# Pool-engine set-up of the constant matrices (identity, its scaled copies, the folding matrix) ahead of the channel loop in the FFT-free convolution and whitening kernel

A Trainium2 kernel in raw Bass, reviewed for correctness before it was run.

## The reference

~~~python
import numpy as np
import jax
import jax.numpy as jnp
def _softmax(x, axis=-1):
    return jax.nn.softmax(x, axis=axis)
def _gelu(x):
    return jax.nn.gelu(x, approximate=True)
def _silu(x):
    return jax.nn.silu(x)
def _sigmoid(x):
    return jax.nn.sigmoid(x)
def _layernorm(x, axis=-1, eps=1e-5):
    m = jnp.mean(x, axis=axis, keepdims=True)
    v = jnp.var(x, axis=axis, keepdims=True)
    return (x - m) / jnp.sqrt(v + eps)
def _scatter_add(tgt, idx, src, axis=0):
    return tgt.at[idx].add(src)
def _segment_sum(src, seg, n):
    return jax.ops.segment_sum(src, seg, n)
kernel_name = 'mk_conv_seq_d2_conv_nhwc256_95fdbd'
def setup_inputs(seed: int = 0):
    np.random.seed(seed)
    _w = jnp.asarray
    def _rec_inputs():
        import jax
        import jax.numpy as jnp
        _gk = jax.random.key(seed)
        x = -0.0003929 + 0.9999 * jax.random.normal(jax.random.fold_in(_gk, 1), (4, 64, 256, 256), jnp.float32)
        return x
    x = _rec_inputs()
    def _L0_conv_setup():
        import jax, jax.numpy as jnp
        import numpy as np
        import math
        B, D_MODEL, EMB, ORDER, SEQ = (4, 64, 33, 64, 256)
        TARGET, FAST_PCT, SLOW_PCT = (0.01, 0.3, 1.5)
        def _pos_emb(L, emb_dim):
            t = jnp.linspace(0.0, 1.0, L)[None, :, None]
            bands = (emb_dim - 1) // 2
            t_r = jnp.linspace(0.0, L - 1.0, L)[None, :, None]
            w = 2.0 * math.pi * t_r / L
            f = jnp.linspace(0.0001, bands - 1.0, bands)[None, None]
            zc = jnp.exp(-1j * f * w)
            z = jnp.concatenate([t, zc.real, zc.imag], axis=-1)
            return (z.astype(jnp.float32), t.astype(jnp.float32))
        def _implicit_filter(z, w1, b1, w2, b2, w3, b3, wo, freq, t, deltas):
            h = jnp.sin(freq * (z @ w1 + b1))
            h = jnp.sin(freq * (h @ w2 + b2))
            h = jnp.sin(freq * (h @ w3 + b3))
            h = h @ wo
            decay = jnp.exp(-t * jnp.abs(deltas))
            return h * decay
        key = jax.random.key(seed)
        ks = jax.random.split(key, 24)
        z, _ = _pos_emb(SEQ, EMB)
        def lin(k, fan_in, fan_out):
            return jax.random.normal(k, (fan_in, fan_out), jnp.float32) / np.sqrt(fan_in)
        inp = {'x': jax.random.normal(ks[0], (B, D_MODEL, SEQ, SEQ), jnp.float32), 'z': z, 'Xw1': lin(ks[1], EMB, ORDER), 'Xb1': jax.random.normal(ks[2], (ORDER,), jnp.float32) * 0.02, 'Xw2': lin(ks[3], ORDER, ORDER), 'Xb2': jax.random.normal(ks[4], (ORDER,), jnp.float32) * 0.02, 'Xw3': lin(ks[5], ORDER, ORDER), 'Xb3': jax.random.normal(ks[6], (ORDER,), jnp.float32) * 0.02, 'Xwo': lin(ks[7], ORDER, D_MODEL), 'Xfreq': jnp.ones((1, ORDER), jnp.float32), 'Yw1': lin(ks[8], EMB, ORDER), 'Yb1': jax.random.normal(ks[9], (ORDER,), jnp.float32) * 0.02, 'Yw2': lin(ks[10], ORDER, ORDER), 'Yb2': jax.random.normal(ks[11], (ORDER,), jnp.float32) * 0.02, 'Yw3': lin(ks[12], ORDER, ORDER), 'Yb3': jax.random.normal(ks[13], (ORDER,), jnp.float32) * 0.02, 'Ywo': lin(ks[14], ORDER, D_MODEL), 'Yfreq': jnp.ones((1, ORDER), jnp.float32), 'bias': jax.random.normal(ks[15], (D_MODEL,), jnp.float32), 'L': SEQ}
        return inp
    _L0_conv_all = _L0_conv_setup()
    _L0_conv_in = {k: v for k, v in _L0_conv_all.items() if k in ('z', 'Xw1', 'Xb1', 'Xw2', 'Xb2', 'Xw3', 'Xb3', 'Xwo', 'Xfreq', 'Yw1', 'Yb1', 'Yw2', 'Yb2', 'Yw3', 'Yb3', 'Ywo', 'Yfreq', 'bias', )}
    del _L0_conv_all
    def _L1_conv_setup():
        import jax, jax.numpy as jnp
        import numpy as np
        BLOCK = 64
        EPS = 0.01
        N_ITER = 5
        STRIDE = 3
        def _isqrt_newton_schulz(A, num_iters):
            dim = A.shape[0]
            normA = jnp.linalg.norm(A)
            Y = A / normA
            I = jnp.eye(dim, dtype=A.dtype)
            Z = jnp.eye(dim, dtype=A.dtype)
            for _ in range(num_iters):
                T = 0.5 * (3.0 * I - Z @ Y)
                Y = Y @ T
                Z = T @ Z
            return Z / jnp.sqrt(normA)
        key = jax.random.key(seed)
        x = jax.random.normal(key, (32, 64, 256, 256), dtype=jnp.float32)
        return {'x': x}
    _L1_conv_all = _L1_conv_setup()
    _L1_conv_in = {k: v for k, v in _L1_conv_all.items() if k in ()}
    del _L1_conv_all
    return {
        "x": x,
        "L0_conv_z": _L0_conv_in["z"],
        "L0_conv_Xw1": _L0_conv_in["Xw1"],
        "L0_conv_Xb1": _L0_conv_in["Xb1"],
        "L0_conv_Xw2": _L0_conv_in["Xw2"],
        "L0_conv_Xb2": _L0_conv_in["Xb2"],
        "L0_conv_Xw3": _L0_conv_in["Xw3"],
        "L0_conv_Xb3": _L0_conv_in["Xb3"],
        "L0_conv_Xwo": _L0_conv_in["Xwo"],
        "L0_conv_Xfreq": _L0_conv_in["Xfreq"],
        "L0_conv_Yw1": _L0_conv_in["Yw1"],
        "L0_conv_Yb1": _L0_conv_in["Yb1"],
        "L0_conv_Yw2": _L0_conv_in["Yw2"],
        "L0_conv_Yb2": _L0_conv_in["Yb2"],
        "L0_conv_Yw3": _L0_conv_in["Yw3"],
        "L0_conv_Yb3": _L0_conv_in["Yb3"],
        "L0_conv_Ywo": _L0_conv_in["Ywo"],
        "L0_conv_Yfreq": _L0_conv_in["Yfreq"],
        "L0_conv_bias": _L0_conv_in["bias"],
    }
def reference(x, L0_conv_z, L0_conv_Xw1, L0_conv_Xb1, L0_conv_Xw2, L0_conv_Xb2, L0_conv_Xw3, L0_conv_Xb3, L0_conv_Xwo, L0_conv_Xfreq, L0_conv_Yw1, L0_conv_Yb1, L0_conv_Yw2, L0_conv_Yb2, L0_conv_Yw3, L0_conv_Yb3, L0_conv_Ywo, L0_conv_Yfreq, L0_conv_bias):
    import jax
    import jax.numpy as jnp
    def _L0_conv_ref(x, z, Xw1, Xb1, Xw2, Xb2, Xw3, Xb3, Xwo, Xfreq, Yw1, Yb1, Yw2, Yb2, Yw3, Yb3, Ywo, Yfreq, bias, L):
        import jax, jax.numpy as jnp
        import numpy as np
        import math
        B, D_MODEL, EMB, ORDER, SEQ = (4, 64, 33, 64, 256)
        TARGET, FAST_PCT, SLOW_PCT = (0.01, 0.3, 1.5)
        def _pos_emb(L, emb_dim):
            t = jnp.linspace(0.0, 1.0, L)[None, :, None]
            bands = (emb_dim - 1) // 2
            t_r = jnp.linspace(0.0, L - 1.0, L)[None, :, None]
            w = 2.0 * math.pi * t_r / L
            f = jnp.linspace(0.0001, bands - 1.0, bands)[None, None]
            zc = jnp.exp(-1j * f * w)
            z = jnp.concatenate([t, zc.real, zc.imag], axis=-1)
            return (z.astype(jnp.float32), t.astype(jnp.float32))
        def _implicit_filter(z, w1, b1, w2, b2, w3, b3, wo, freq, t, deltas):
            h = jnp.sin(freq * (z @ w1 + b1))
            h = jnp.sin(freq * (h @ w2 + b2))
            h = jnp.sin(freq * (h @ w3 + b3))
            h = h @ wo
            decay = jnp.exp(-t * jnp.abs(deltas))
            return h * decay
        d_model = x.shape[1]
        t = jnp.linspace(0.0, 1.0, L)[None, :, None].astype(jnp.float32)
        max_dec = math.log(TARGET) / FAST_PCT
        min_dec = math.log(TARGET) / SLOW_PCT
        deltas = jnp.linspace(min_dec, max_dec, d_model)[None, None].astype(jnp.float32)
        hx = _implicit_filter(z, Xw1, Xb1, Xw2, Xb2, Xw3, Xb3, Xwo, Xfreq, t, deltas)
        hy = _implicit_filter(z, Yw1, Yb1, Yw2, Yb2, Yw3, Yb3, Ywo, Yfreq, t, deltas)
        k = jnp.einsum('ijk,imk->ijmk', hx, hy)[0]
        k = jnp.transpose(k, (2, 0, 1))
        fft_size = 2 * L
        k_f = jnp.fft.rfft2(k, s=(fft_size, fft_size)) / fft_size
        u_f = jnp.fft.rfft2(x.astype(jnp.float32), s=(fft_size, fft_size))
        y = jnp.fft.irfft2(u_f * k_f, s=(fft_size, fft_size))[..., :L, :L]
        out = y + x * bias[:, None, None]
        return out.astype(x.dtype)
    def _L1_conv_ref(x):
        import jax, jax.numpy as jnp
        import numpy as np
        BLOCK = 64
        EPS = 0.01
        N_ITER = 5
        STRIDE = 3
        def _isqrt_newton_schulz(A, num_iters):
            dim = A.shape[0]
            normA = jnp.linalg.norm(A)
            Y = A / normA
            I = jnp.eye(dim, dtype=A.dtype)
            Z = jnp.eye(dim, dtype=A.dtype)
            for _ in range(num_iters):
                T = 0.5 * (3.0 * I - Z @ Y)
                Y = Y @ T
                Z = T @ Z
            return Z / jnp.sqrt(normA)
        N, C, H, W = x.shape
        B = BLOCK
        x1 = jnp.transpose(x, (1, 0, 2, 3)).reshape(B, -1)
        x1_s = x1[:, ::STRIDE ** 2]
        mean1 = jnp.mean(x1_s, axis=-1, keepdims=True)
        xc = x1 - mean1
        cov = x1_s @ x1_s.T / x1_s.shape[1] + EPS * jnp.eye(B, dtype=x.dtype)
        deconv = _isqrt_newton_schulz(cov, N_ITER)
        out = deconv @ xc
        out = jnp.transpose(out.reshape(C, N, H, W), (1, 0, 2, 3))
        return out
    def _gn(v, G=32, eps=1e-5):
        B_, H_, W_, C_ = v.shape
        g = v.reshape(B_, H_, W_, G, C_ // G)
        m = jnp.mean(g, axis=(1, 2, 4), keepdims=True)
        s = jnp.var(g, axis=(1, 2, 4), keepdims=True)
        return ((g - m) / jnp.sqrt(s + eps)).reshape(v.shape)
    def _ln_c(v, eps=1e-6):
        m = jnp.mean(v, axis=-1, keepdims=True)
        s = jnp.var(v, axis=-1, keepdims=True)
        return (v - m) / jnp.sqrt(s + eps)
    def _ln_t(v, eps=1e-5):
        m = jnp.mean(v, axis=-1, keepdims=True)
        s = jnp.var(v, axis=-1, keepdims=True)
        return (v - m) / jnp.sqrt(s + eps)
    def _to_tokens(v):
        B_, H_, W_, C_ = v.shape
        return v.reshape(B_, H_ * W_, C_)
    def _from_tokens(t, like):
        return t.reshape(like.shape)
    x = _L0_conv_ref(x, L0_conv_z, L0_conv_Xw1, L0_conv_Xb1, L0_conv_Xw2, L0_conv_Xb2, L0_conv_Xw3, L0_conv_Xb3, L0_conv_Xwo, L0_conv_Xfreq, L0_conv_Yw1, L0_conv_Yb1, L0_conv_Yw2, L0_conv_Yb2, L0_conv_Yw3, L0_conv_Yb3, L0_conv_Ywo, L0_conv_Yfreq, L0_conv_bias, 256)
    x = _L1_conv_ref(x)
    return x
_drawn_inputs = setup_inputs
def setup_inputs(seed=0):
    import zlib
    import numpy as np
    out = dict(_drawn_inputs(seed))
    spreads = {'L0_conv_Xfreq': (1.0, 0.6), 'L0_conv_Yfreq': (1.0, 0.6)}
    factors = {'L0_conv_z': 3.814,
     'L0_conv_Xw1': 3.858,
     'L0_conv_Xb1': 8.0,
     'L0_conv_Xw2': 3.776,
     'L0_conv_Xb2': 8.0,
     'L0_conv_Xw3': 3.671,
     'L0_conv_Xb3': 8.0,
     'L0_conv_Xwo': 3.584,
     'L0_conv_Yw1': 3.619,
     'L0_conv_Yb1': 8.0,
     'L0_conv_Yw2': 3.422,
     'L0_conv_Yb2': 8.0,
     'L0_conv_Yw3': 3.61,
     'L0_conv_Yb3': 8.0,
     'L0_conv_Ywo': 3.562}
    for name, (base, spread) in spreads.items():
        noise = np.random.default_rng([zlib.crc32(name.encode()), seed]).standard_normal(out[name].shape)
        drawn = base * np.exp(spread * noise) if base else spread * noise
        out[name] = jnp.asarray(drawn.astype(out[name].dtype))
    for name, factor in factors.items():
        out[name] = (out[name] * factor).astype(out[name].dtype)
    return out
~~~

## The kernel before

This version failed with a data race:

~~~text
RaceCondition: Serialization hazard (Pool instruction with Q7 core 4 reading SBUF partitions 64-79 then Pool instruction with Q7 core 0 reading SBUF partitions 64-79): the earlier instruction is Pool instruction #20 and engine Pool is only synchronized with Pool instructions through #18 when the current instruction issues; two Q7 cores both reading, or both writing, the same 16 SBUF partitions at the same time can corrupt data and hang the Pool engine (seen on trn2 hardware). Make the Pool engine wait for the earlier instruction's completion before it issues the current one.
Earlier instruction:
I-889 :  PL TensorScalarPtr out=[dt.float32@ident_eps_set:[[128, 128], [1, 128]]] in=[dt.float32@ident_set:[[128, 128], [1, 128]], 0.01] op0=AluOpType.mult reverse0=False op1=AluOpType.bypass reverse1=False apply_transpose=False is_tensor_scalar_addr=False is_scalar_tensor_tensor=False is_tensor_tensor_scan=False negate_second_output=False 
Current instruction:
I-891 :  PL TensorCopy out=[dt.float32@twice_set+8192:[[128, 64], [1, 64]]] in=[dt.float32@ident_set+8256:[[128, 64], [1, 64]]] 
~~~

~~~python
import math
from contextlib import ExitStack
import concourse.bass as bass
from concourse import mybir
F32 = mybir.dt.float32
F32R = mybir.dt.float32r
I32 = mybir.dt.int32
ALU = mybir.AluOpType
ACT = mybir.ActivationFunctionType
AX_X = mybir.AxisListType.X
P = 128
B, C, S = 4, 64, 256
EMB, ORDER = 33, 64
HB = S // P
IMG = HB * S
STRIDE = 9
GROUPS = -(-S // STRIDE)
N_SAMPLES = -(-(B * S * S) // STRIDE)
EPS = 0.01
N_ITER = 5
PAIRS = B // 2
GLEN = S + P
MAGIC = 1.5 * 2.0 ** 23
TWO_PI = 2 * math.pi
PI_HI = 6.28125
PI_MID = math.floor((TWO_PI - PI_HI) * 2.0 ** 21) / 2.0 ** 21
PI_LO = TWO_PI - PI_HI - PI_MID
PI_BELOW = 3.1415925
MIN_DEC = -math.log(0.01) / 1.5
MAX_DEC = -math.log(0.01) / 0.3
UNROLL = 4
X_SLOTS = 4
TROWS = 4
TILES = PAIRS * (P // TROWS)
T_SLOTS = 16
O_SLOTS = 4
UNITS = 2
def conv_whiten(nc, x, first, hidden, columns, bias, out):
    g_dram = nc.dram_tensor("filters", [2 * C, GLEN], F32, kind="Internal").ap()
    y_dram = nc.dram_tensor("convolved", [C, P, B * IMG], F32, kind="Internal").ap()
    with ExitStack() as ctx:
        def sb(name, shape, dt=F32):
            return ctx.enter_context(nc.sbuf_tensor(name, shape, dt))
        def sem(name):
            return ctx.enter_context(nc.semaphore(name))
        XW, YW, PW = B * IMG, B * IMG, B * HB * GROUPS * STRIDE
        ZPAIRS, ZW = B * HB * GROUPS // 2, 2 * C + 1
        z_cols = ZPAIRS * ZW
        arena_cols = X_SLOTS * XW + 2 * YW + 2 * PW + z_cols
        arena = sb("arena", [P, arena_cols])
        at = 0
        x_sb = [arena[:, at + k * XW:at + (k + 1) * XW] for k in range(X_SLOTS)]
        at += X_SLOTS * XW
        y_sb = [arena[:, at + k * YW:at + (k + 1) * YW] for k in range(2)]
        at += 2 * YW
        masked = [arena[:, at + k * PW:at + (k + 1) * PW].rearrange("p (i w) -> p i w", i=B * HB)
                  for k in range(2)]
        at += 2 * PW
        z_sb = arena[:, at:at + z_cols].rearrange("p (r m) -> p r m", m=ZW)
        mask_scratch = [arena[:, at + k * YW:at + (k + 1) * YW] for k in range(3)]
        TW = TROWS * IMG
        t_in = [arena[:, k * TW:(k + 1) * TW] for k in range(at // TW)]
        filter_space, block_space, mask = (sb(n, [P, TW]) for n in ("filter_space", "block_space", "mask"))
        t_in += [filter_space[:, :], block_space[:, :], mask[:, :]]
        t_in += [sb(f"t_in_own{k}", [P, TW])[:, :] for k in range(2)]
        early = len(t_in)
        t_out = [arena[:, at + k * TW:at + (k + 1) * TW] for k in range(O_SLOTS)]
        t_in += [arena[:, at + k * TW:at + (k + 1) * TW] for k in range(O_SLOTS, z_cols // TW)]
        assert len(t_in) == T_SLOTS
        assert TW == B * HB * S
        hankel = [block_space[:, k * 2 * S:(k + 1) * 2 * S].rearrange("p (f n) -> p f n", f=2)
                  for k in range(2)]
        t_hi = [sb(f"t_hi{k}", [P, 2, S], F32R) for k in range(2)]
        t_lo = [sb(f"t_lo{k}", [P, 2, S], F32R) for k in range(2)]
        t_f32 = [sb(f"t_f32{k}", [P, 2, P]) for k in range(2)]
        x_hi = [sb(f"x_hi{k}", [P, B, S], F32R) for k in range(2)]
        x_lo = [sb(f"x_lo{k}", [P, B, S], F32R) for k in range(2)]
        v_hi = [sb(f"v_hi{k}", [P, 2, S], F32R) for k in range(2)]
        v_lo = [sb(f"v_lo{k}", [P, 2, S], F32R) for k in range(2)]
        v_f32 = [sb(f"v_f32{k}", [P, 2, S]) for k in range(2)]
        bias_sb = sb("bias_sb", [P, C])
        first_sb = block_space[0:EMB, 4 * S:4 * S + 2 * ORDER + S]
        w_sb = block_space[:, 6 * S:6 * S + 3 * P].rearrange("p (l n) -> p l n", l=3)
        col = sb("col", [P, 4])
        arg, turns, hid, pos_f, pos, decay = (filter_space[:, k * S:(k + 1) * S] for k in range(6))
        pos_i = pos_f.bitcast(I32)
        chan_i, chan = sb("chan_i", [P, 1], I32), sb("chan", [P, 1])
        rate = sb("rate", [P, 1])
        filt = filter_space[:, 6 * S:6 * S + GLEN]
        ident, ident15, ident_eps = (sb(n, [P, P]) for n in ("ident", "ident15", "ident_eps"))
        halves, twice, sums = sb("halves", [P, P]), sb("twice", [P, P]), sb("sums", [P, C + 1])
        cov = sb("cov", [P, P])
        ym = [sb(f"ym{k}", [P, P]) for k in range(2)]
        zm = [sb(f"zm{k}", [P, P]) for k in range(2)]
        rest = at + z_cols // TW * TW
        assert rest + 3 * P <= arena_cols
        sq, tm, dmat = (arena[:, rest + k * P:rest + (k + 1) * P] for k in range(3))
        small = sb("small", [P, 8])
        ps = ctx.enter_context(nc.psum_tensor("ps", [P, 8, S * 2], F32))
        ps_v = [ps[:, 2 * k:2 * k + 2, :] for k in range(2)]
        ps_y = [ps[:, 4 + 2 * k:6 + 2 * k, :] for k in range(2)]
        params_loaded, bias_loaded, w_zeroed = sem("params_loaded"), sem("bias_loaded"), sem("w_zeroed")
        pool_step, ident_ready = sem("pool_step"), sem("ident_ready")
        index_ready, mask_ready = sem("index_ready"), sem("mask_ready")
        pos_ready, f_mm, f_dve, f_sin = sem("pos_ready"), sem("f_mm"), sem("f_dve"), sem("f_sin")
        filt_zeroed, rate_ready = sem("filt_zeroed"), sem("rate_ready")
        decay_ready, filt_ready, filt_stored = sem("decay_ready"), sem("filt_ready"), sem("filt_stored")
        x_loaded = [sem(f"x_loaded{k}") for k in range(X_SLOTS)]
        hankel_loaded = [sem(f"hankel_loaded{k}") for k in range(2)]
        flipped, t_lo_done = sem("flipped"), sem("t_lo_done")
        x_hi_done, x_lo_done = sem("x_hi_done"), sem("x_lo_done")
        v_mm, v_hi_done, v_lo_done = sem("v_mm"), sem("v_hi_done"), sem("v_lo_done")
        y_mm, y_done, masked_done, z_done = sem("y_mm"), sem("y_done"), sem("masked_done"), sem("z_done")
        y_stored = [sem(f"y_stored{k}") for k in range(2)]
        cov_mm, n_mm, n_dve, n_act = sem("cov_mm"), sem("n_mm"), sem("n_dve"), sem("n_act")
        z_last_done = sem("z_last_done")
        sums_ready, d_ready = sem("sums_ready"), sem("d_ready")
        t_loaded = [sem(f"t_loaded{k}") for k in range(T_SLOTS)]
        t_mm = [sem(f"t_mm{u}") for u in range(UNITS)]
        t_act, t_dve = sem("t_act"), sem("t_dve")
        t_stored = [sem(f"t_stored{k}") for k in range(O_SLOTS)]
        def channels(eng, step):
            n = C // UNROLL
            for cc in range(UNROLL):
                step(0, cc)
            with eng.Fori(1, n - 1) as i:
                for cc in range(UNROLL):
                    step(i, cc)
            for cc in range(UNROLL):
                step(n - 1, cc)
        def wait(eng, s, value):
            if not isinstance(value, int) or value > 0:
                eng.wait_ge(s, value)
        def channel(i, cc):
            return i * UNROLL + cc
        def known(i, c):
            return not isinstance(i, int) or 0 <= c < C
        def stored_before(t, k):
            return (t - k % O_SLOTS) * (32 // O_SLOTS)
        def tile_loop(eng, step):
            bodies = TILES // T_SLOTS
            for k in range(T_SLOTS):
                step(k, k, 0)
            with eng.Fori(1, bodies - 1) as j:
                for k in range(T_SLOTS):
                    step(j * T_SLOTS + k, k, j)
            for t in range((bodies - 1) * T_SLOTS, TILES):
                step(t, t % T_SLOTS, t // T_SLOTS)
        def bank(k, u):
            return (k % 2) * 4 + 2 * u
        last_slot = (C - 1) % 2
        per_pair = B * HB // PAIRS
        def masked_pair(pair):
            return masked[last_slot][:, pair * per_pair:(pair + 1) * per_pair, 0:S]
        def y_pair(pair):
            return y_sb[last_slot].rearrange("p (i w) -> p i w", w=S)[:, pair * per_pair:(pair + 1) * per_pair, :]
        def mask_pair(pair):
            return mask[:].rearrange("p (i w) -> p i w", w=S)[:, pair * per_pair:(pair + 1) * per_pair, :]
        def row_block_0(slot):
            return x_sb[slot].rearrange("p (b h w) -> p b h w", b=B, h=HB)[:, :, 0, :]
        def z_of(c):
            return z_sb[:, :, 0:2 * C].rearrange("p r (j c) -> p r j c", j=2)[:, :, :, c]
        block = ctx.enter_context(nc.Block())
        @block.sync
        def _(sp):
            sp.dma_start(first_sb, first).then_inc(params_loaded, 16)
            sp.dma_start(col[:], columns).then_inc(params_loaded, 16)
            sp.wait_ge(w_zeroed, 1)
            for k in range(2):
                h = slice(k * ORDER, (k + 1) * ORDER)
                sp.dma_start(w_sb[h, :, h], hidden[h, :].rearrange("p (l n) -> p l n", l=3)
                             ).then_inc(params_loaded, 16)
            def load_x(i, cc, ahead):
                c = channel(i, cc + ahead)
                if not known(i, c):
                    return
                wait(sp, y_done, PAIRS * (c - X_SLOTS) + PAIRS)
                sp.dma_start(x_sb[(cc + ahead) % X_SLOTS], x[bass.ds(c, 1), :, :].rearrange("o p n -> (o p) n")).then_inc(
                    x_loaded[(cc + ahead) % X_SLOTS], 16)
            def load_hankel(i, cc, ahead):
                c = channel(i, cc + ahead)
                if not known(i, c):
                    return
                k = (cc + ahead) % 2
                wait(sp, flipped, c - 1)
                wait(sp, t_lo_done, c - 1)
                src = bass.AP(tensor=g_dram.tensor, offset=c * GLEN, ap=[[1, P], [C * GLEN, 2], [1, S]])
                sp.dma_start(hankel[k], src).then_inc(hankel_loaded[k], 16)
            def store_y(i, cc, behind):
                c = channel(i, cc - behind)
                if not known(i, c):
                    return
                k = (cc - behind) % 2
                wait(sp, y_done, PAIRS * (c + 1))
                sp.dma_start(y_dram[bass.ds(c, 1), :, :].rearrange("o p n -> (o p) n"), y_sb[k]).then_inc(y_stored[k], 16)
            for c in range(X_SLOTS - 1):
                load_x(0, 0, c)
            sp.dma_start(bias_sb[:], bias.to_broadcast([P, C])).then_inc(bias_loaded, 16)
            sp.wait_ge(filt_ready, 1)
            sp.dma_start(g_dram, filt).then_inc(filt_stored, 16)
            sp.wait_ge(filt_stored, 16)
            load_hankel(0, 0, 0)
            load_hankel(0, 0, 1)
            def step(i, cc):
                load_hankel(i, cc, 2)
                load_x(i, cc, X_SLOTS - 1)
                store_y(i, cc, 1)
            channels(sp, step)
            store_y(C // UNROLL - 1, UNROLL, 1)
            for k in range(2):
                sp.wait_ge(y_stored[k], 16 * (C // 2))
            sp.wait_ge(z_done, C - 1)
            sp.wait_ge(z_last_done, PAIRS)
            sp.wait_ge(y_done, PAIRS * C)
            def load_tile(t, k):
                for b in range(2):
                    src = bass.AP(tensor=y_dram.tensor,
                                  offset=(t - k % PAIRS) * (TROWS * B * IMG // PAIRS) + (k % PAIRS * 2 + b) * IMG,
                                  ap=[[P * B * IMG, C], [B * IMG, TROWS], [1, IMG]])
                    sp.dma_start(t_in[k][b * C:(b + 1) * C, :].rearrange("c (r n) -> c r n", r=TROWS),
                                 src).then_inc(t_loaded[k], 16)
            def store_tile(t, k):
                for b in range(2):
                    dst = bass.AP(tensor=out.tensor,
                                  offset=(t - k % PAIRS) * (TROWS * S // PAIRS) + (k % PAIRS * 2 + b) * C * S * S,
                                  ap=[[S * S, C], [P * S, HB], [1, TROWS * S]])
                    sp.dma_start(dst, t_out[k % O_SLOTS][b * C:(b + 1) * C, :].rearrange(
                        "c (h n) -> c h n", h=HB)).then_inc(t_stored[k % O_SLOTS], 16)
            def tile(t, k, j):
                if not isinstance(t, int) or t + T_SLOTS < TILES:
                    sp.wait_ge(t_mm[UNITS - 1], t + 1)
                    load_tile(t + T_SLOTS, k)
                sp.wait_ge(t_act, t + 1)
                sp.wait_ge(t_dve, t + 1)
                store_tile(t, k)
            for k in range(early):
                load_tile(k, k)
            sp.wait_ge(cov_mm, 1)
            for k in range(early, T_SLOTS):
                load_tile(k, k)
            tile_loop(sp, tile)
            for k in range(O_SLOTS):
                sp.wait_ge(t_stored[k], 32 * (TILES // O_SLOTS))
        @block.gpsimd
        def _(pool):
            n_step = [0]
            def chained(ins):
                n_step[0] += 1
                ins.then_inc(pool_step, 1)
                pool.wait_ge(pool_step, n_step[0])
            def split_x(i, cc, ahead):
                c = channel(i, cc + ahead)
                if not known(i, c):
                    return
                k = (cc + ahead) % 2
                wait(pool, x_hi_done, c + 1)
                nc.gpsimd.tensor_tensor(x_lo[k][:], row_block_0((cc + ahead) % X_SLOTS),
                                        x_hi[k][:].bitcast(F32), ALU.subtract).then_inc(x_lo_done, 1)
            nc.gpsimd.memset(w_sb, 0.0).then_inc(w_zeroed, 1)
            nc.gpsimd.iota(pos_i, pattern=[[-1, S]], base=S - 1, channel_multiplier=0)
            chained(nc.gpsimd.iota(chan_i[:], pattern=[[0, 1]], base=0, channel_multiplier=1))
            nc.gpsimd.tensor_copy(pos, pos_i)
            nc.gpsimd.tensor_copy(chan[:], chan_i[:]).then_inc(pos_ready, 1)
            nc.gpsimd.memset(filt, 0.0).then_inc(filt_zeroed, 1)
            nc.gpsimd.memset(small[:], 0.0).then_inc(filt_zeroed, 1)
            split_x(0, 0, 0)
            nc.gpsimd.iota(mask_scratch[0].bitcast(I32).rearrange("p (b h w) -> p b h w", b=B, h=HB),
                           pattern=[[(S * S) % STRIDE, B], [(S * P) % STRIDE, HB], [1, S]],
                           base=0, channel_multiplier=S % STRIDE).then_inc(index_ready, 1)
            for k in range(2):
                nc.gpsimd.memset(masked[k][:, :, S:], 0.0)
            chained(nc.gpsimd.memset(ident[:], 0.0))
            chained(nc.gpsimd.affine_select(out=ident[:], in_=ident[:], compare_op=ALU.not_equal, fill=1.0,
                                            base=0, pattern=[[-1, P]], channel_multiplier=1))
            nc.gpsimd.tensor_scalar(ident15[:], ident[:], 1.5, None, ALU.mult)
            nc.gpsimd.tensor_scalar(ident_eps[:], ident[:], EPS, None, ALU.mult)
            for k in range(2):
                nc.gpsimd.tensor_copy(twice[0:C, k * C:(k + 1) * C], ident[0:C, 0:C])
                nc.gpsimd.tensor_copy(twice[C:P, k * C:(k + 1) * C], ident[C:P, C:P])
            nc.gpsimd.memset(cov[:], 0.0)
            nc.gpsimd.memset(halves[:], 0.5).then_inc(ident_ready, 1)
            nc.gpsimd.memset(z_sb[:, :, 2 * C:], 1.0).then_inc(ident_ready, 1)
            pool.wait_ge(ident_ready, 2)
            def mask_y(i, cc, behind):
                c = channel(i, cc - behind)
                if not known(i, c):
                    return
                k = (cc - behind) % 2
                wait(pool, y_done, PAIRS * (c + 1))
                wait(pool, z_done, c - 1)
                nc.gpsimd.tensor_tensor(masked[k][:, :, 0:S], y_sb[k].rearrange("p (i w) -> p i w", w=S),
                                        mask[:].rearrange("p (i w) -> p i w", w=S),
                                        ALU.mult).then_inc(masked_done, 1)
            def step(i, cc):
                split_x(i, cc, 1)
                mask_y(i, cc, 1)
            channels(pool, step)
            pool.wait_ge(y_done, PAIRS * C - 1)
            pool.wait_ge(z_done, C - 2)
            nc.gpsimd.tensor_tensor(masked_pair(0), y_pair(0), mask_pair(0), ALU.mult).then_inc(masked_done, 1)
        @block.scalar
        def _(act):
            def flip(i, cc, ahead):
                c = channel(i, cc + ahead)
                if not known(i, c):
                    return
                k = (cc + ahead) % 2
                act.wait_ge(hankel_loaded[k], 16 * (c // 2 + 1) if isinstance(c, int)
                            else 16 * (i * (UNROLL // 2) + (cc + ahead) // 2 + 1))
                wait(act, y_mm, PAIRS * (c - 1))
                wait(act, t_lo_done, c - 1)
                nc.scalar.copy(t_f32[k][:], hankel[k][:, :, :P - 1:-1])
                nc.scalar.copy(t_hi[k][:], hankel[k][:, :, ::-1]).then_inc(flipped, 1)
            def round_x(i, cc, ahead):
                c = channel(i, cc + ahead)
                if not known(i, c):
                    return
                k = (cc + ahead) % X_SLOTS
                act.wait_ge(x_loaded[k], 16 * (c // X_SLOTS + 1) if isinstance(c, int)
                            else 16 * (i + (cc + ahead) // X_SLOTS + 1))
                wait(act, v_mm, PAIRS * (c - 1))
                nc.scalar.copy(x_hi[(cc + ahead) % 2][:], row_block_0(k)).then_inc(x_hi_done, 1)
            def round_v(i, cc, pair):
                q = channel(i, cc) * PAIRS + pair
                wait(act, v_mm, q + 1)
                wait(act, y_mm, q - 1)
                nc.scalar.copy(v_f32[pair][:], ps_v[pair][:, :, S:2 * S])
                nc.scalar.copy(v_hi[pair][:], ps_v[pair][:, :, 0:S]).then_inc(v_hi_done, 1)
            act.wait_ge(rate_ready, 1)
            nc.scalar.activation(decay, pos, ACT.Exp, scale=rate[:]).then_inc(decay_ready, 1)
            round_x(0, 0, 0)
            for layer in range(3):
                act.wait_ge(f_dve, layer + 1)
                nc.scalar.activation(hid, arg, ACT.Sin).then_inc(f_sin, 1)
            flip(0, 0, 0)
            def step(i, cc):
                round_x(i, cc, 1)
                round_v(i, cc, 0)
                flip(i, cc, 1)
                round_v(i, cc, 1)
            channels(act, step)
            act.wait_ge(filt_zeroed, 2)
            nc.scalar.activation(small[:, 7:8], small[:, 7:8], ACT.Sqrt)
            act.wait_ge(n_mm, 1)
            nc.scalar.activation(small[:, 1:2], ps[:, 0, 0:1], ACT.Sqrt).then_inc(n_act, 1)
            act.wait_ge(n_act, 1)
            nc.scalar.activation(small[:, 3:4], small[:, 1:2], ACT.Sqrt).then_inc(n_act, 1)
            act.wait_ge(d_ready, 1)
            def tile(t, k, j):
                act.wait_ge(t_mm[0], t + 1)
                wait(act, t_stored[k % O_SLOTS], stored_before(t, k))
                src = ps[:, bank(k, 0):bank(k, 0) + 2, :].rearrange("p r (h w) -> p r h w", h=HB)
                dst = t_out[k % O_SLOTS].rearrange("p (h r w) -> p r h w", h=HB, r=TROWS)[:, 0:2]
                nc.scalar.activation(dst, src, ACT.Identity, bias=small[:, 6:7]).then_inc(t_act, 1)
            tile_loop(act, tile)
        @block.vector
        def _(dve):
            step_sem = ctx.enter_context(nc.semaphore("dve_step"))
            n_step = [0]
            def chained(ins):
                n_step[0] += 1
                ins.then_inc(step_sem, 1)
                dve.wait_ge(step_sem, n_step[0])
            dve.wait_ge(pos_ready, 1)
            step = (MAX_DEC - MIN_DEC) / (C - 1)
            chained(nc.vector.tensor_scalar(rate[0:C, :], chan[0:C, :], -step, -MIN_DEC, ALU.mult, ALU.add))
            chained(nc.vector.tensor_scalar(rate[C:P, :], chan[C:P, :], -step, C * step - MIN_DEC, ALU.mult, ALU.add))
            nc.vector.tensor_scalar(rate[:], rate[:], 1.0 / (S - 1), None, ALU.mult).then_inc(rate_ready, 1)
            dve.wait_ge(params_loaded, 16 * 4)
            for layer in range(3):
                dve.wait_ge(f_mm, layer + 1)
                chained(nc.vector.tensor_scalar(arg, ps[:, 0, 0:S], col[:, layer:layer + 1], col[:, 3:4],
                                                ALU.add, ALU.mult))
                chained(nc.vector.tensor_scalar(turns, arg, 1.0 / TWO_PI, MAGIC, ALU.mult, ALU.add))
                chained(nc.vector.tensor_scalar(turns, turns, MAGIC, None, ALU.subtract))
                for part in (PI_HI, PI_MID, PI_LO):
                    chained(nc.vector.scalar_tensor_tensor(arg, turns, -part, arg, ALU.mult, ALU.add))
                nc.vector.tensor_scalar(arg, arg, PI_BELOW, -PI_BELOW, ALU.min, ALU.max).then_inc(f_dve, 1)
                dve.wait_ge(f_sin, layer + 1)
            dve.wait_ge(decay_ready, 1)
            chained(nc.vector.tensor_scalar(decay[0:C, :], decay[0:C, :], 1.0 / (2 * S), None, ALU.mult))
            dve.wait_ge(filt_zeroed, 1)
            dve.wait_ge(f_mm, 4)
            nc.vector.tensor_tensor(filt[:, 0:S], ps[:, 0, 0:S], decay, ALU.mult).then_inc(filt_ready, 1)
            dve.wait_ge(index_ready, 1)
            idx, near = mask_scratch[1], mask_scratch[2]
            chained(nc.vector.tensor_copy(idx, mask_scratch[0].bitcast(I32)))
            chained(nc.vector.tensor_scalar(near, idx, 1.0 / STRIDE, MAGIC, ALU.mult, ALU.add))
            chained(nc.vector.tensor_scalar(near, near, MAGIC, float(STRIDE), ALU.subtract, ALU.mult))
            chained(nc.vector.tensor_tensor(idx, idx, near, ALU.subtract))
            nc.vector.tensor_scalar(mask[:], idx, 0.0, None, ALU.is_equal).then_inc(mask_ready, 1)
            def split_v(i, cc, pair):
                q = channel(i, cc) * PAIRS + pair
                wait(dve, v_hi_done, q + 1)
                nc.vector.tensor_tensor(v_lo[pair][:], ps_v[pair][:, :, 0:S],
                                        v_hi[pair][:].bitcast(F32), ALU.subtract).then_inc(v_lo_done, 1)
            def split_t(i, cc, ahead):
                c = channel(i, cc + ahead)
                if not known(i, c):
                    return
                k = (cc + ahead) % 2
                wait(dve, flipped, c + 1)
                nc.vector.tensor_tensor(t_lo[k][:], hankel[k][:, :, ::-1], t_hi[k][:].bitcast(F32),
                                        ALU.subtract).then_inc(t_lo_done, 1)
            def finish_y(i, cc, pair):
                c = channel(i, cc)
                if not known(i, c):
                    return
                q = c * PAIRS + pair
                if pair == 0:
                    stored = 16 * (c // 2) if isinstance(c, int) else 16 * (i * (UNROLL // 2) + cc // 2)
                    wait(dve, y_stored[cc % 2], stored)
                    wait(dve, masked_done, c - 1)
                wait(dve, y_mm, q + 1)
                half = slice(pair * 2 * IMG, (pair + 1) * 2 * IMG)
                nc.vector.scalar_tensor_tensor(y_sb[cc % 2][:, half], x_sb[cc % X_SLOTS][:, half],
                                               bias_sb[:, bass.ds(c, 1)],
                                               ps_y[pair].rearrange("p a n -> p (a n)"),
                                               ALU.mult, ALU.add).then_inc(y_done, 1)
            def sum_masked(i, cc, behind):
                c = channel(i, cc - behind)
                if not known(i, c):
                    return
                wait(dve, masked_done, c + 1)
                nc.vector.tensor_reduce(z_of(bass.ds(c, 1)).rearrange("p r j o -> p r (j o)"),
                                        masked[(cc - behind) % 2].rearrange("p i w -> p (i w)").rearrange(
                                            "p (r j u) -> p r j u", j=2, u=STRIDE),
                                        AX_X, ALU.add).then_inc(z_done, 1)
            split_t(0, 0, 0)
            dve.wait_ge(bias_loaded, 16)
            def step(i, cc):
                split_v(i, cc, 0)
                finish_y(i, cc - 1, 1)
                split_t(i, cc, 1)
                sum_masked(i, cc, 2)
                split_v(i, cc, 1)
                finish_y(i, cc, 0)
            channels(dve, step)
            last = C // UNROLL - 1
            sum_masked(last, UNROLL, 2)
            finish_y(last, UNROLL - 1, 1)
            def sum_pair(pair):
                w = ZPAIRS // PAIRS
                nc.vector.tensor_reduce(z_of(C - 1)[:, pair * w:(pair + 1) * w, :],
                                        masked[last_slot][:, pair * per_pair:(pair + 1) * per_pair, :].rearrange(
                                            "p i w -> p (i w)").rearrange("p (r j u) -> p r j u", j=2, u=STRIDE),
                                        AX_X, ALU.add).then_inc(z_last_done, 1)
            dve.wait_ge(masked_done, C)
            sum_pair(0)
            dve.wait_ge(y_done, PAIRS * C)
            chained(nc.vector.tensor_tensor(masked_pair(1), y_pair(1), mask_pair(1), ALU.mult))
            sum_pair(1)
            dve.wait_ge(cov_mm, 1)
            for k in range(2):
                h = slice(k * C, (k + 1) * C)
                nc.vector.tensor_copy(sums[h, 0:C], ps[h, 0, h])
            nc.vector.tensor_copy(sums[:, C:C + 1], ps[:, 0, 2 * C:ZW]).then_inc(sums_ready, 1)
            dve.wait_ge(cov_mm, 2)
            for k in range(2):
                h = slice(k * C, (k + 1) * C)
                chained(nc.vector.scalar_tensor_tensor(cov[h, h], ps[h, 1, 0:C], 1.0 / N_SAMPLES,
                                                       ident_eps[h, h], ALU.mult, ALU.add))
            nc.vector.tensor_scalar(small[:, 5:6], ps[:, 1, C:C + 1], 1.0 / N_SAMPLES, None, ALU.mult)
            chained(nc.vector.tensor_tensor(sq, cov[:], cov[:], ALU.mult))
            nc.vector.tensor_reduce(small[:, 0:1], sq, AX_X, ALU.add).then_inc(n_dve, 1)
            dve.wait_ge(n_act, 1)
            chained(nc.vector.reciprocal(small[:, 2:3], small[:, 1:2]))
            nc.vector.tensor_scalar(ym[0][:], cov[:], small[:, 2:3], None, ALU.mult).then_inc(n_dve, 1)
            dve.wait_ge(n_act, 2)
            chained(nc.vector.reciprocal(small[:, 4:5], small[:, 3:4]))
            n = 1
            for it in range(N_ITER):
                if it == 0:
                    nc.vector.scalar_tensor_tensor(tm, ym[0][:], -0.5, ident15[:], ALU.mult, ALU.add
                                                   ).then_inc(n_dve, 1)
                else:
                    n += 1
                    dve.wait_ge(n_mm, n)
                    nc.vector.scalar_tensor_tensor(tm, ps[:, 1, 0:P], -0.5, ident15[:], ALU.mult, ALU.add
                                                   ).then_inc(n_dve, 1)
                a = (it + 1) % 2
                if it < N_ITER - 1:
                    n += 1
                    dve.wait_ge(n_mm, n)
                    nc.vector.tensor_copy(ym[a][:], ps[:, 2, 0:P])
                    nc.vector.tensor_copy(zm[a][:], ps[:, 3, 0:P]).then_inc(n_dve, 1)
                else:
                    n += 1
                    dve.wait_ge(n_mm, n)
                    nc.vector.tensor_scalar(dmat, ps[:, 3, 0:P], small[:, 4:5], None, ALU.mult).then_inc(n_dve, 1)
            dve.wait_ge(n_mm, n + 1)
            nc.vector.tensor_scalar(small[:, 6:7], ps[:, 1, 0:1], -1.0, None, ALU.mult).then_inc(d_ready, 1)
            dve.wait_ge(d_ready, 1)
            def tile(t, k, j):
                dve.wait_ge(t_mm[1], t + 1)
                wait(dve, t_stored[k % O_SLOTS], stored_before(t, k))
                src = ps[:, bank(k, 1):bank(k, 1) + 2, :].rearrange("p r (h w) -> p r h w", h=HB)
                dst = t_out[k % O_SLOTS].rearrange("p (h r w) -> p r h w", h=HB, r=TROWS)[:, 2:4]
                nc.vector.tensor_scalar(dst, src, small[:, 6:7], None, ALU.add).then_inc(t_dve, 1)
            tile_loop(dve, tile)
        @block.tensor
        def _(pe):
            mm = nc.tensor.matmul
            pe.wait_ge(params_loaded, 16 * 4)
            mm(ps[:, 0, 0:S], first_sb[:, 0:2 * ORDER], first_sb[:, 2 * ORDER:], start=True, stop=True
               ).then_inc(f_mm, 1)
            for layer in range(3):
                pe.wait_ge(f_sin, layer + 1)
                mm(ps[:, 0, 0:S], w_sb[:, layer, :], hid, start=True, stop=True).then_inc(f_mm, 1)
            pe.wait_ge(filt_ready, 1)
            def toeplitz(o, hi, lo, block1, k, f):
                for im in range(2):
                    for m in range(HB):
                        cols = slice(m * P, (m + 1) * P)
                        wide = o[:, im, m * S:(m + 1) * S]
                        mm(wide, hi[:, im, cols], t_hi[k][:, f, :], start=True, stop=False)
                        mm(wide, hi[:, im, cols], t_lo[k][:, f, :], start=False, stop=False)
                        mm(wide, lo[:, im, cols], t_hi[k][:, f, :], start=False, stop=False)
                        last = mm(o[:, im, m * S + P:(m + 1) * S], block1[:, im, cols], t_f32[k][:, f, :],
                                  start=False, stop=True)
                return last
            def make_v(i, cc, pair):
                c = channel(i, cc)
                if not known(i, c):
                    return
                q = c * PAIRS + pair
                if pair == 0:
                    wait(pe, x_lo_done, c + 1)
                    wait(pe, t_lo_done, c + 1)
                wait(pe, v_lo_done, q - 1)
                images = slice(pair * 2, pair * 2 + 2)
                toeplitz(ps_v[pair], x_hi[cc % 2][:, images, :], x_lo[cc % 2][:, images, :],
                         x_sb[cc % X_SLOTS].rearrange("p (b h w) -> p b h w", b=B, h=HB)[:, images, 1, :],
                         cc % 2, 0).then_inc(v_mm, 1)
            def make_y(i, cc, pair):
                q = channel(i, cc) * PAIRS + pair
                wait(pe, v_lo_done, q + 1)
                wait(pe, y_done, q - 1)
                toeplitz(ps_y[pair], v_hi[pair], v_lo[pair], v_f32[pair], cc % 2, 1).then_inc(y_mm, 1)
            make_v(0, 0, 0)
            def step(i, cc):
                make_v(i, cc, 1)
                make_y(i, cc, 0)
                make_v(i, cc + 1, 0)
                make_y(i, cc, 1)
            channels(pe, step)
            pe.wait_ge(z_done, C - 1)
            pe.wait_ge(ident_ready, 2)
            for r in range(ZPAIRS):
                if r % (ZPAIRS // PAIRS) == 0:
                    pe.wait_ge(z_last_done, r // (ZPAIRS // PAIRS) + 1)
                last = mm(ps[:, 0, 0:ZW], z_sb[:, r, 0:2 * C], z_sb[:, r, :],
                          start=(r == 0), stop=(r == ZPAIRS - 1))
            last.then_inc(cov_mm, 1)
            pe.wait_ge(sums_ready, 1)
            mm(ps[:, 1, 0:C + 1], twice[:], sums[:], start=True, stop=True).then_inc(cov_mm, 1)
            pe.wait_ge(n_dve, 1)
            mm(ps[:, 0, 0:1], halves[:], small[:, 0:1], start=True, stop=True).then_inc(n_mm, 1)
            n = 2
            for it in range(N_ITER):
                a = it % 2
                zz = ident if it == 0 else zm[a]
                if it > 0:
                    n += 1
                    pe.wait_ge(n_dve, n)
                    mm(ps[:, 1, 0:P], zz[:], ym[a][:], start=True, stop=True).then_inc(n_mm, 1)
                n += 1
                pe.wait_ge(n_dve, n)
                if it < N_ITER - 1:
                    mm(ps[:, 2, 0:P], ym[a][:], tm, start=True, stop=True)
                mm(ps[:, 3, 0:P], tm, zz[:], start=True, stop=True).then_inc(n_mm, 1)
            pe.wait_ge(n_dve, n + 1)
            mm(ps[:, 1, 0:1], dmat, small[:, 5:6], start=True, stop=True).then_inc(n_mm, 1)
            pe.wait_ge(d_ready, 1)
            def tile(t, k, j):
                pe.wait_ge(t_loaded[k], 32 * (j + 1))
                for u in range(UNITS):
                    wait(pe, t_dve if u else t_act, t - 1)
                    for r in range(2):
                        row = 2 * u + r
                        last = mm(ps[:, bank(k, u) + r, :], dmat, t_in[k][:, row * IMG:(row + 1) * IMG],
                                  start=True, stop=True)
                    last.then_inc(t_mm[u], 1)
            tile_loop(pe, tile)
def kernel(**inputs):
    import numpy as np
    import concourse.bacc as bacc
    from concourse.bass_utils import run_bass_kernel_spmd
    a = {k: np.asarray(v) for k, v in inputs.items()}
    x = a["x"].reshape(B, C, HB, P, S).transpose(1, 3, 0, 2, 4).reshape(C, P, B * IMG)
    def both(name):
        return np.concatenate([a[f"L0_conv_{n}{name}"].reshape(ORDER, -1) for n in "XY"], axis=0)
    arrays = {
        "x": x,
        "first": np.concatenate([a["L0_conv_Xw1"], a["L0_conv_Yw1"], a["L0_conv_z"][0, ::-1, :].T], axis=1),
        "hidden": np.concatenate([both("w2"), both("w3"), both("wo")], axis=1),
        "columns": np.concatenate([both("b1"), both("b2"), both("b3"), both("freq")], axis=1),
        "bias": a["L0_conv_bias"].reshape(1, C),
    }
    arrays = {k: np.ascontiguousarray(v) for k, v in arrays.items()}
    nc = bacc.Bacc("TRN2", target_bir_lowering=False, num_devices=1)
    aps = [nc.dram_tensor(k, v.shape, mybir.dt.from_np(v.dtype), kind="ExternalInput").ap()
           for k, v in arrays.items()]
    out = nc.dram_tensor("out", [B, C, S, S], F32, kind="ExternalOutput").ap()
    conv_whiten(nc, *aps, out)
    r = run_bass_kernel_spmd(nc, [arrays], core_ids=[0])
    return r.results[0]["out"]
~~~

## The change

The kernel does the long 2-D convolution as two Toeplitz matmul stages per channel, gathers strided samples for a covariance, runs Newton-Schulz on it, and applies the whitening matrix to every tile. The Pool engine prepares the constants for this. The folding matrix `twice` was built with copies on partition halves, and the half starting at partition 64 put a different Q7 core on partitions 64-79 than the preceding full-height instruction had. The change builds `twice` as the sum of the two column halves of `ident` with full 128-partition instructions, so each core stays on its own 16 partitions.

~~~diff
--- before.py
+++ after.py
@@ -274,10 +274,9 @@
                                             base=0, pattern=[[-1, P]], channel_multiplier=1))
             nc.gpsimd.tensor_scalar(ident15[:], ident[:], 1.5, None, ALU.mult)
             nc.gpsimd.tensor_scalar(ident_eps[:], ident[:], EPS, None, ALU.mult)
             for k in range(2):
-                nc.gpsimd.tensor_copy(twice[0:C, k * C:(k + 1) * C], ident[0:C, 0:C])
-                nc.gpsimd.tensor_copy(twice[C:P, k * C:(k + 1) * C], ident[C:P, C:P])
+                nc.gpsimd.tensor_tensor(twice[:, k * C:(k + 1) * C], ident[:, 0:C], ident[:, C:P], ALU.add)
             nc.gpsimd.memset(cov[:], 0.0)
             nc.gpsimd.memset(halves[:], 0.5).then_inc(ident_ready, 1)
             nc.gpsimd.memset(z_sb[:, :, 2 * C:], 1.0).then_inc(ident_ready, 1)
             pool.wait_ge(ident_ready, 2)
~~~

## The check

The check is the build for the chip, then a run in the instruction-level simulator with its race detector on. The run must end, and the outputs must be finite and agree with the reference within bounds. The ways it can end:

A. it passes
B. a data race: two accesses to the same memory (SBUF, PSUM or DRAM) that nothing orders, a PSUM bank conflict among them
C. a semaphore race: a wait that different increments can meet, or an increment or clear that is not ordered with a wait and can change what the wait sees
D. deadlock or hang: instructions wait on each other for ever, whether the build finds the cycle, the simulator stops, or the run times out
E. NaN or inf turns up in an output or on the way
F. wrong values: finite, but they differ from the reference by more than the check allows
G. a read of memory that was never written or still holds another tile's data, or an access out of bounds
H. the build refuses the kernel: no space, an operand or instruction that the hardware rules do not allow, or a check of the builder such as low-precision accumulation
I. the chip stops the program with an error

## The review, before the run

**The changed lines.** `tensor_tensor(twice[:, k*C:(k+1)*C], ident[:, 0:C], ident[:, C:P], ALU.add)` gives 1 at (p, kC+c) exactly when c equals p mod 64. The old copies gave the same values. `ident` is ready, since both the memset and `affine_select` are `chained`. All operands are fp32 in SBUF and start at partition 0. Every Pool instruction now covers 128 partitions, so the reported Q7 hazard is closed.

**Least trusted: `z_sb` against `mask_scratch`.** The earlier run stopped at the `twice` copies, so the Pool instructions behind them are untested. One is `nc.gpsimd.memset(z_sb[:, :, 2 * C:], 1.0)`.

Both `z_sb` and `mask_scratch` begin at `arena[:, at]`. `z_sb` has 116 rows of width ZW = 129, so the memset writes columns 128, 257, 386 and so on. `mask_scratch` takes the first 3 × 2048 = 6144 columns. Rows r = 0..46 of the ones column therefore fall inside it: 15 in scratch 0, 16 in `idx`, 16 in `near`.

- Pool writes scratch 0 by iota and raises `index_ready`.
- DVE waits `index_ready, 1`, reads scratch 0, and writes and reads `idx` and `near`. It then raises `mask_ready`.
- Pool issues the ones memset after waiting only on its own `pool_step`, and on `x_hi_done` ≥ 1 in `split_x(0, 0, 0)`.

No engine waits on `mask_ready`. The `x_hi_done` increment comes from ACT after `rate_ready`, long before the mask arithmetic on DVE. In the other direction, `index_ready` covers Pool only through the iota. The later `pos_ready`, `filt_zeroed` and `f_mm` waits do not reach the memset either. Neither order is enforced.

The likely timing makes it real. ACT does `round_x(0, 0, 0)` before the three `Sin` layers. From there Pool needs one subtract of 1024 elements, one iota of 2048 and a few small instructions. DVE still has three layers of seven dependent instructions, each with a matmul and an activation between. Pool probably stores 1.0 into scratch 0 first. DVE's `tensor_copy(idx, ...)` then reads those bytes without being ordered behind the memset, which the race detector should report.

Without a detector, the mask would read float bits as indices in 15 columns. The `idx` and `near` writes would also erase ones in up to 32 of the 116 rows, spoiling the mean.

**Checked and found safe.**
- `twice`, `halves`, `cov`, `ident15` and `ident_eps`: PE waits `ident_ready, 2` after the memsets, and DVE inherits that through `cov_mm`.
- `mask` read by Pool: `y_done` comes from DVE instructions later than the mask write.
- `masked`: Pool waits `z_done ≥ c-1` before rewriting a slot; DVE waits `masked_done ≥ c+1` before reducing it.
- The last channel is split: Pool does pair 0 and DVE pair 1, with `z_last_done` counted to 2.
- `params_loaded`: four DMAs, wait of 64. `w_sb` is zeroed before the two block loads through `w_zeroed`.
- `hankel`, `first_sb` and `w_sb` occupy columns 0-1023, 1024-1407 and 1536-1919 of `block_space`, so they are disjoint.
- T slots: 8 + 3 + 2 + 3 = 16, matching the assert. Early loads wait for `y_stored`, `z_done`, `z_last_done` and `y_done`; those over `z_sb` wait for `cov_mm`.
- `t_stored`: 16 stores per slot at 32 each; `stored_before` agrees.
- PSUM: PE reuses the pair banks only after `y_done` and `v_lo_done`, and the tile banks after `t_act` and `t_dve`.
- The build should accept it: the new instruction is an ordinary fp32 Pool add, and the rest already built.

Chances: A 6%, B 86%, C 1%, D 1%, E 1%, F 3%, G 1%, H 1%, I 0%.

Forecast: B.

## The result

The version failed with a data race.

~~~text
RaceCondition: Single-core race (core 0)
READ(arena) without proper synchronization with prior op WRITE(arena) which is Pool instruction #25, but this READ is only synchronized with Pool instructions through #14.
Prior Instruction I-894 :  PL Memset out=[dt.float32@arena_set+16592:[[31428, 128], [129, 116]]] mode=Const constant=1065353216  update:S[ident_ready]++1
Current Instruction I-1503 : DVE TensorCopy wait:S[index_ready]>=1 out=[dt.float32@arena_set+18512:[[31428, 128], [1, 2048]]] in=[dt.int32@arena_set+16464:[[31428, 128], [1, 2048]]]  update:S[dve_step]++1
~~~

## The repair

A later version passed the same check. Against the failing version:

~~~diff
--- before.py
+++ after.py
@@ -278,6 +278,7 @@
                 nc.gpsimd.tensor_tensor(twice[:, k * C:(k + 1) * C], ident[:, 0:C], ident[:, C:P], ALU.add)
             nc.gpsimd.memset(cov[:], 0.0)
             nc.gpsimd.memset(halves[:], 0.5).then_inc(ident_ready, 1)
+            pool.wait_ge(mask_ready, 1)
             nc.gpsimd.memset(z_sb[:, :, 2 * C:], 1.0).then_inc(ident_ready, 1)
             pool.wait_ge(ident_ready, 2)
             def mask_y(i, cc, behind):
~~~

## Why

**Two views of one stretch of SBUF.** Both `z_sb` and `mask_scratch` begin at `arena[:, at]`.

- The four x slots take 8192 columns, the two y slots 4096, and the two `masked` slots 2 × 2088 = 4176, so `at` is 16464.
- `z_sb` has 116 rows of `ZW` = 129. Its ones column starts at 16464 + 128 = 16592 and steps by 129. That is the tool's `arena_set+16592` with `[129, 116]`.
- `mask_scratch[0]` starts at 16464 and `mask_scratch[1]`, which is `idx`, at 18512. Those are the `in` and `out` of the DVE copy in the message.

Offsets 128 + 129r stay below 2048 for r = 0 to 14, so the memset writes 15 words per partition inside scratch 0. Rows 15 to 30 fall in `idx` and rows 31 to 46 in `near`.

**What orders the two.** DVE's reader is `nc.vector.tensor_copy(idx, mask_scratch[0].bitcast(I32))`, behind `dve.wait_ge(index_ready, 1)`. Pool raises `index_ready` on the iota that fills scratch 0.

The earlier run's message numbers the `ident_eps` instruction #20. Counting engine instructions back from it gives `ident15` #19, `affine_select` #18, the `ident` memset #17, the two `masked` memsets #16 and #15, and the iota #14. Counting forward in the changed version gives the two `tensor_tensor` adds #21 and #22, `cov` #23, `halves` #24 and the ones memset #25. This matches "Pool instruction #25" and "only synchronized with Pool instructions through #14".

Nothing made Pool wait for DVE's mask code either. Before the memset, Pool waits only for `pool_step` and for the `x_hi_done` of `split_x(0, 0, 0)`, which ACT raises before the three `Sin` layers. DVE reaches the mask code only after those layers. `mask_ready` was raised but no engine waited on it.

**The repair.** `pool.wait_ge(mask_ready, 1)` stands directly before the memset. `mask_ready` is raised by the `is_equal` instruction, the last reader of `idx`. The scratch operations before it are each `chained`, so all use of scratch 0, `idx` and `near` is complete when the wait passes. That orders the memset behind the copy's read and also behind DVE's writes to `idx` and `near`. It is a cure, not a silenced check.

No cycle arises: the Pool signals DVE needs to get there (`pos_ready`, the first `filt_zeroed`, `index_ready`, and `w_zeroed` through SP) are all raised earlier in Pool's code. The later version passed.

**What has nothing to do with it.** The `tensor_tensor` lines for `twice` did not create this race, and the passing version keeps them. The memset and the mask code were the same in the earlier version, whose report concerned the `ident_eps` instruction and one of the copies, both of which stand before the memset in Pool's code.

**Not settled.** No run shows what values the unordered version would have produced.

## On a chip

Yes, it could do harm: if the memset lands first, DVE reads the bits of 1.0 as sample indices in 15 columns and then overwrites the ones in rows 15 to 46 with index arithmetic, which spoils the sum used for the mean. The Trainium skill's "Trainium Architecture — The Big Picture" states that engines run in parallel and that unsynchronised access to the same memory is a real hazard; the damage follows from the code's overlapping addresses, and the chip outcome is not run.

## The review in hindsight

The review was right and named the pair that the tool reported. The deciding step was to look past the edited lines at Pool instructions the earlier run had not vouched for: "so the Pool instructions behind them are untested". From there it set the two views of `arena[:, at]` side by side, counted 15, 16 and 16 rows of overlap, and noticed that "No engine waits on `mask_ready`". Its likely order also agrees with the simulated run: the tool shows the memset as the earlier operation and the copy as the current one.

One small slip: it says "The later `pos_ready`, `filt_zeroed` and `f_mm` waits do not reach the memset either". In DVE's code those waits stand before `index_ready`, not after it. The conclusion holds, since none of them covers the memset.

## What to carry to other kernels

When a race report stops a run, the instructions after it have not been cleared; trace them again before trusting a fix to the reported line. For each pair of views cut from one buffer, compute the offsets and find the wait that orders each engine's last use of one against the first write of the other, in both directions. A semaphore that is raised and never waited on is a strong place to look: here it was the missing order.
